# Final-batch tail: SiLU in one activation per feature block, output projection, residual add and store handed over chunk by chunk

A Trainium2 kernel in raw Bass, reviewed for correctness before it was run.

## The reference

~~~python
import numpy as np
import jax
import jax.numpy as jnp
def _softmax(x, axis=-1):
    return jax.nn.softmax(x, axis=axis)
def _gelu(x):
    return jax.nn.gelu(x, approximate=True)
def _silu(x):
    return jax.nn.silu(x)
def _sigmoid(x):
    return jax.nn.sigmoid(x)
def _layernorm(x, axis=-1, eps=1e-05):
    m = jnp.mean(x, axis=axis, keepdims=True)
    v = jnp.var(x, axis=axis, keepdims=True)
    return (x - m) / jnp.sqrt(v + eps)
def _scatter_add(tgt, idx, src, axis=0):
    return tgt.at[idx].add(src)
def _segment_sum(src, seg, n):
    return jax.ops.segment_sum(src, seg, n)
kernel_name = 'mk_cond_seq_d1_seqx_r4_3995c1'
def setup_inputs(seed: int=0):
    np.random.seed(seed)
    _w = jnp.asarray
    def _rec_inputs():
        import jax
        import jax.numpy as jnp
        _rk = jax.random.key(seed)
        x = 7.22e-05 + 1 * jax.random.normal(jax.random.fold_in(_rk, 1), (8, 512, 256), jnp.float32)
        _lenS = 512 - jax.random.randint(jax.random.fold_in(_rk, 7), (8,), 0, max(1, 512 // 4) + 1, jnp.int32)
        _lenS2 = 512 - jax.random.randint(jax.random.fold_in(_rk, 8), (8,), 0, max(1, 512 // 4) + 1, jnp.int32)
        cond_2048 = 0.00386106 + 1.00199 * jax.random.normal(jax.random.fold_in(_rk, 11), (8, 512), jnp.float32)
        _validS = jnp.arange(512)[None, :] < _lenS[:, None]
        _validS2 = jnp.arange(512)[None, :] < _lenS2[:, None]
        _causal = jnp.tril(jnp.ones((512, 512), dtype=bool))
        mask_BxS_ff1 = jnp.where(jnp.ones((8, 512), dtype=bool), 1.0, 0.0).astype(jnp.float32)
        return (x, cond_2048, mask_BxS_ff1)
    x, cond_2048, mask_BxS_ff1 = _rec_inputs()
    def _L0_cond_setup():
        import jax, jax.numpy as jnp
        import numpy as np
        B, T, D, H, TE = (8, 256, 256, 16, 512)
        LN_EPS = 1e-05
        def layer_norm(x, w, b):
            m = jnp.mean(x, axis=-1, keepdims=True)
            v = jnp.var(x, axis=-1, keepdims=True)
            return (x - m) / jnp.sqrt(v + LN_EPS) * w + b
        key = jax.random.key(seed)
        ks = jax.random.split(key, 8)
        s = lambda k, sh: jax.random.normal(k, sh, jnp.float32) * 0.02
        return dict(x=jax.random.normal(ks[0], (B, T, D), jnp.float32), emb=jax.random.normal(ks[1], (B, TE), jnp.float32), src_mask=jnp.ones((B, T), jnp.float32), norm_w=jnp.ones((D,), jnp.float32), norm_b=jnp.zeros((D,), jnp.float32), q_w=s(ks[2], (D, D)), q_b=jnp.zeros((D,), jnp.float32), k_w=s(ks[3], (D, D)), k_b=jnp.zeros((D,), jnp.float32), v_w=s(ks[4], (D, D)), v_b=jnp.zeros((D,), jnp.float32), emb_w=s(ks[5], (TE, 2 * D)), emb_b=jnp.zeros((2 * D,), jnp.float32), sb_norm_w=jnp.ones((D,), jnp.float32), sb_norm_b=jnp.zeros((D,), jnp.float32), out_w=s(ks[6], (D, D)), out_b=jnp.zeros((D,), jnp.float32))
    _L0_cond_all = _L0_cond_setup()
    _L0_cond_in = {k: v for k, v in _L0_cond_all.items() if k in ('norm_w', 'norm_b', 'q_w', 'q_b', 'k_w', 'k_b', 'v_w', 'v_b', 'emb_w', 'emb_b', 'sb_norm_w', 'sb_norm_b', 'out_w', 'out_b')}
    del _L0_cond_all
    return {'x': x, 'cond_2048': cond_2048, 'mask_BxS_ff1': mask_BxS_ff1, 'L0_cond_norm_w': _L0_cond_in['norm_w'], 'L0_cond_norm_b': _L0_cond_in['norm_b'], 'L0_cond_q_w': _L0_cond_in['q_w'], 'L0_cond_q_b': _L0_cond_in['q_b'], 'L0_cond_k_w': _L0_cond_in['k_w'], 'L0_cond_k_b': _L0_cond_in['k_b'], 'L0_cond_v_w': _L0_cond_in['v_w'], 'L0_cond_v_b': _L0_cond_in['v_b'], 'L0_cond_emb_w': _L0_cond_in['emb_w'], 'L0_cond_emb_b': _L0_cond_in['emb_b'], 'L0_cond_sb_norm_w': _L0_cond_in['sb_norm_w'], 'L0_cond_sb_norm_b': _L0_cond_in['sb_norm_b'], 'L0_cond_out_w': _L0_cond_in['out_w'], 'L0_cond_out_b': _L0_cond_in['out_b']}
def reference(x, cond_2048, mask_BxS_ff1, L0_cond_norm_w, L0_cond_norm_b, L0_cond_q_w, L0_cond_q_b, L0_cond_k_w, L0_cond_k_b, L0_cond_v_w, L0_cond_v_b, L0_cond_emb_w, L0_cond_emb_b, L0_cond_sb_norm_w, L0_cond_sb_norm_b, L0_cond_out_w, L0_cond_out_b):
    import jax
    import jax.numpy as jnp
    def _L0_cond_ref(x, emb, src_mask, norm_w, norm_b, q_w, q_b, k_w, k_b, v_w, v_b, emb_w, emb_b, sb_norm_w, sb_norm_b, out_w, out_b):
        import jax, jax.numpy as jnp
        import numpy as np
        B, T, D, H, TE = (8, 256, 256, 16, 512)
        LN_EPS = 1e-05
        def layer_norm(x, w, b):
            m = jnp.mean(x, axis=-1, keepdims=True)
            v = jnp.var(x, axis=-1, keepdims=True)
            return (x - m) / jnp.sqrt(v + LN_EPS) * w + b
        Bx, Tx, Dx = x.shape
        xn = layer_norm(x, norm_w, norm_b)
        q = (xn @ q_w + q_b).reshape(Bx, Tx, H, -1)
        k = (xn @ k_w + k_b).reshape(Bx, Tx, H, -1)
        att = jnp.einsum('bnhl,bmhl->bnmh', q, k)
        mask = src_mask.reshape(Bx, 1, Tx, 1)
        att = att + (1.0 - mask) * -1000000.0
        att = jax.nn.softmax(att, axis=2)
        v = ((xn @ v_w + v_b) * src_mask[:, :, None]).reshape(Bx, Tx, H, -1)
        y = jnp.einsum('bnmh,bmhl->bnhl', att, v).reshape(Bx, Tx, Dx)
        e = jax.nn.silu(emb) @ emb_w + emb_b
        scale, shift = jnp.split(e[:, None, :], 2, axis=2)
        h = layer_norm(y, sb_norm_w, sb_norm_b) * (1.0 + scale) + shift
        h = jax.nn.silu(h) @ out_w + out_b
        return x + h
    x = _L0_cond_ref(x, cond_2048, mask_BxS_ff1, L0_cond_norm_w, L0_cond_norm_b, L0_cond_q_w, L0_cond_q_b, L0_cond_k_w, L0_cond_k_b, L0_cond_v_w, L0_cond_v_b, L0_cond_emb_w, L0_cond_emb_b, L0_cond_sb_norm_w, L0_cond_sb_norm_b, L0_cond_out_w, L0_cond_out_b)
    return x
_drawn_inputs = setup_inputs
def setup_inputs(seed=0):
    import zlib
    import numpy as np
    out = dict(_drawn_inputs(seed))
    spreads = {'L0_cond_norm_w': (1.0, 0.6),
     'L0_cond_norm_b': (0.0, 0.272),
     'L0_cond_q_b': (0.0, 0.8),
     'L0_cond_k_b': (0.0, 2.0),
     'L0_cond_v_b': (0.0, 0.1),
     'L0_cond_emb_b': (0.0, 0.1),
     'L0_cond_sb_norm_w': (1.0, 0.2),
     'L0_cond_sb_norm_b': (0.0, 0.364),
     'L0_cond_out_b': (0.0, 0.1)}
    factors = {'L0_cond_q_w': 2.667}
    for name, (base, spread) in spreads.items():
        noise = np.random.default_rng([zlib.crc32(name.encode()), seed]).standard_normal(out[name].shape)
        drawn = base * np.exp(spread * noise) if base else spread * noise
        out[name] = jnp.asarray(drawn.astype(out[name].dtype))
    for name, factor in factors.items():
        out[name] = (out[name] * factor).astype(out[name].dtype)
    return out
~~~

## The kernel before

This version passed the check below.

Parts that the change does not touch are left out, as marked.

~~~python
from contextlib import ExitStack
import concourse.bass as bass
from concourse import mybir
F32 = mybir.dt.float32
BF16 = mybir.dt.bfloat16
ALU = mybir.AluOpType
ACT = mybir.ActivationFunctionType
AXIS_X = mybir.AxisListType.X
P = 128
B, T, D = 8, 512, 256
HEADS = 16
HD = D // HEADS
TE = 512
EPS = 1e-5
MASKED = 1000000.0
CH = T // P
KD = D // P
KE = TE // P
GH = 4
NG = HEADS // GH
GC = GH * HD
STEPS = NG * CH
UNITS = STEPS * GH
MAX_LEAD = 6
PAIRS = GH // 2
P_SLOTS = 4
ST_BANKS = 2
PARTS = 3
COPIES = PARTS + 1
HALF = P // 2
ROWS_PROD = 3 * HD
ROWS_MX = PARTS + ROWS_PROD
ROW_MAX = ROWS_MX
ROWS_ALL = HALF + ROWS_MX
VW = 32
X_DMAS = 2
QK_DMAS = 2 * KD + 2
V_DMAS = 2
EMB_DMAS = 9
OWN_DMAS = 6
REST_DMAS = 4
TWO_ONES = 1.0 + 0x3F80 / 2 ** 23
A, Z, AZ = (0,), (1,), (0, 1)
JOBS = {
# ... lines 45 to 50 left out
FIRST_JOBS = {1: ("xturn", 0, 1, AZ), 2: ("xturn", 1, 1, AZ), 3: ("proj", 0, 1, AZ), 5: ("vproj", 0, 1, AZ),
              6: ("proj", 1, 1, AZ), 7: ("vproj", 1, 1, AZ), 8: ("proj", 2, 1, AZ)}
SIDE = {1: ("yturn", 3, -1), 5: ("yturn", 0, 0), 7: ("hturn", 0, -1), 9: ("yturn", 1, 0),
        11: ("hturn", 1, -1), 13: ("yturn", 2, 0)}
LAST_JOBS = {0: ("proj", 3, 0, AZ), 9: ("outp", 0, -1, A), 10: ("outp", 0, -1, Z), 11: ("outp", 1, -1, A),
             12: ("outp", 1, -1, Z)}
LAST_SIDE = {1: ("yturn", 3, -1), 5: ("yturn", 0, 0), 6: ("hturn", 0, -1), 7: ("hturn", 1, -1),
             9: ("yturn", 1, 0), 13: ("yturn", 2, 0)}
LAST_LATE = {(1, 2): ("proj", 3, 0), (7, 2): ("hturn", 0, -1), (8, 2): ("hturn", 1, -1)}
WIDE_STEP = 11
TURNS = {2: 1, 6: 2, 10: 3, 14: 4}
TURN_OF = {3: 2, 0: 6, 1: 10, 2: 14}
LATE = {(1, 2): ("proj", 3, 0), (6, 1): ("proj", 0, 1), (8, 2): ("hturn", 0, -1), (10, 1): ("proj", 1, 1),
        (12, 2): ("hturn", 1, -1), (14, 1): ("proj", 2, 1)}
LATE_FIRST = {(11, 0): ("proj", 1, 1), (14, 1): ("proj", 2, 1)}
X_STAT = {(10, 2): (0,), (11, 0): (1,), (11, 2): (2,), (12, 0): (3,), (13, 0): (4,)}
Y_STAT = {(2, 2): (0,), (3, 0): (1,), (3, 2): (2,), (4, 0): (3, 4)}
X_STAT_FIRST = 5
TURN_STEP = 8
EMBEDDING = {13: (0,), 14: (1, 2), 15: (3,)}
EMBEDDING_LOADS = (0, 1, 2, 3, 5, 6, 7, 9, 10)
WARM_FIRST = {2: 5, 8: 4}
WARM_MASK = 12
WARM_MAX = {(0, 0): 3, (0, 1): 3, (1, 0): 3, (1, 1): 3, (2, 0): 3, (2, 1): 3, (3, 0): 3, (3, 1): 6,
            (4, 0): 3, (4, 1): 3, (5, 0): 3, (6, 0): 3}
WARM_LAST = 18
WARM_TAIL = 5
# ... lines 78 to 114 left out
def attention_layer(nc, x, cond, mask, norm_w, norm_b, q_w, q_b, k_w, k_b, v_w, v_b,
                    emb_w, emb_b, sb_w, sb_b, out_w, out_b, out):
    with ExitStack() as ctx:
        def sb(name, shape, dt=F32):
            return ctx.enter_context(nc.sbuf_tensor(name, shape, dt))
        def psum(name, shape, dt=F32):
            return ctx.enter_context(nc.psum_tensor(name, shape, dt))
        def sem(name):
            return ctx.enter_context(nc.semaphore(name))
# ... lines 124 to 171 left out
        v_rows = sb("v_rows", [P, CH, HEADS, VW])
        probs = sb("probs", [P, P_SLOTS, GH, T])
        y_t = sb("y_t", [P, T])
        y_recip = sb("y_recip", [P, CH, GH])
        y = sb("y", [P, CH, D])
        y_stats = sb("y_stats", [P, CH, 6])
        y_mv = sb("y_mv", [P, CH, 2])
        y_last_stats = sb("y_last_stats", [P, CH, 2, 6])
        y_negmean = sb("y_negmean", [P, CH])
        y_vareps = sb("y_vareps", [P, CH])
        y_rstd = sb("y_rstd", [P, CH])
        y_norm = sb("y_norm", [P, CH, D])
        h_tanh = sb("h_tanh", [P, KD, T])
        h_lin = sb("h_lin", [P, KD, T])
        h_t = sb("h_t", [P, KD, T])
        x_res = sb("x_res", [P, CH, D])
        out_sb = sb("out_sb", [P, CH, D])
        st_ps = [psum(f"st_ps{i}", [P, T]) for i in range(ST_BANKS)]
        mx_ps = [psum(f"mx_ps{i}", [P, 2, T]) for i in range(PAIRS)]
        pv_ps = psum("pv_ps", [P, T])
        job_ps = psum("job_ps", [P, T])
        qk_dram = nc.dram_tensor("qk_dram", (NG, COPIES, HD, 2 * GH, T), BF16, kind="Internal").ap()
        mask_dram = nc.dram_tensor("mask_dram", (B, PARTS, T), BF16, kind="Internal").ap()
        x_loaded = sem("x_loaded")
        res_loaded = sem("res_loaded")
        cond_loaded = sem("cond_loaded")
        mask_loaded = sem("mask_loaded")
        norm_loaded = sem("norm_loaded")
        qk_loaded = sem("qk_loaded")
        v_loaded = sem("v_loaded")
        mask_saved = sem("mask_saved")
# ... lines 203 to 212 left out
        tanh_ready = sem("tanh_ready")
        mask_turned = sem("mask_turned")
        mask_col_ready = sem("mask_col_ready")
        silu_ready = sem("silu_ready")
        cond_turned = sem("cond_turned")
        cond_ready = sem("cond_ready")
        emb_ready = sem("emb_ready")
        emb_loaded = sem("emb_loaded")
        maskp_ready = sem("maskp_ready")
        setup_chain = sem("setup_chain")
        pool_chain = sem("pool_chain")
        split_chain = sem("split_chain")
        setup_done = sem("setup_done")
        last_norm = [sem(f"last_norm{i}") for i in range(2)]
        last_turned = sem("last_turned")
        last_tanh = sem("last_tanh")
        last_lin = sem("last_lin")
        last_h = sem("last_h")
        max_ready = sem("max_ready")
        st_ready = sem("st_ready")
        pv_done = sem("pv_done")
        turned = {k: sem(f"{k}_done") for k in ("proj", "yturn", "cturn", "xturn", "hturn", "outp", "vproj")}
        max_done = sem("max_done")
        exp_done = sem("exp_done")
        full_ready = sem("full_ready")
        part0_ready = sem("part0_ready")
        rest_ready = sem("rest_ready")
        part1_ready = sem("part1_ready")
        part2_ready = sem("part2_ready")
        max_split = sem("max_split")
        xt_ready = sem("xt_ready")
        v_plain_ready = sem("v_plain_ready")
        v_biased_ready = sem("v_biased_ready")
        v_ready = sem("v_ready")
# ... lines 247 to 265 left out
        out_dram = out.rearrange("b (c p) f -> b p c f", p=P)
        def batch_of(view, batch):
            return view[bass.ds(batch, 1)].rearrange("a p c f -> (a p) c f")
        def emptied(kind, i, batch):
# ... lines 270 to 285 left out
            for back in range(t - 1, t - STEPS, -1):
                if isinstance(b, int) and b == 0 and back < 0:
                    return None
                job = job_at(b, back)
                if job and 1 in job[3]:
                    return emptied(*job[0:3])
            return None
        def run(engine, body, stop=B - 1):
            for b in (-1, 0, 1):
                body(b)
            with engine.Fori(2, stop) as b:
                body(b)
            for b in range(stop, B + 1):
                body(b)
        last_ps = [[mx_ps[i][:, k, :] for k in range(KD)] for i in range(2)]
        last_out = [job_ps, st_ps[1]]
        wide_ps = [st_ps[0][:, :], st_ps[1][:, :], mx_ps[1][:, 0, :], mx_ps[1][:, 1, :]]
        def st_bank(b, t, h):
            return wide_ps[h] if wide(b, t) else st_ps[h % ST_BANKS][:, :]
        def in_prologue(batch, i):
            return isinstance(batch, int) and batch == 0 and i < NG - 1
        def last_body(b):
            return isinstance(b, int) and b == B
        def copies(i, side, own, rest):
            heads = slice(side * GH + PAIRS * own, side * GH + PAIRS * (own + 1))
            of = qk_dram[i, rest:rest + PARTS, :, heads, :].rearrange("s l h t -> l s (h t)")
            return of if side == 0 else of[:, ::-1]
        def fill_rows(engine, i, half, own):
            at = HALF * half + PARTS
            heads = slice(PAIRS * own, PAIRS * (own + 1))
            filled = own_filled[i] if half == own else rest_filled[i]
# ... lines 317 to 330 left out
        def _(pe):
# ... lines 332 to 338 left out
            for c in range(CH):
                mm = pe.transpose(st_ps[0][:, c * B:(c + 1) * B], mask_in[:, c * P:(c + 1) * P], ident[0:B, 0:B])
            mm.then_inc(mask_turned, 1)
            keep_warm(pv_ps, WARM_MASK)
            def turn_cond():
                pe.wait_ge(silu_ready, 1)
                for k in range(KE):
                    mm = pe.transpose(st_ps[1][:, k * B:(k + 1) * B], cond_silu[:, k * P:(k + 1) * P], ident[0:B, 0:B])
                mm.then_inc(cond_turned, 1)
            def embedding(m):
                if m == 0:
# ... lines 350 to 352 left out
                for k in range(KE):
                    mm = pe.matmul(job_ps[:, m * B:(m + 1) * B], w_e[:, k, m * P:(m + 1) * P], cond_t[:, k, :],
                                   start=(k == 0), stop=(k == KE - 1))
                mm.then_inc(emb_ready, 1)
            def max_quad(b, t):
                ahead = t + MAX_LEAD
# ... lines 359 to 386 left out
            def max_turn(b, t):
# ... lines 388 to 390 left out
                pe.wait_ge(max_done, PAIRS * CH * (NG * d + i + 1))
                pe.transpose(mx_ps[1][0:GH * CH, 0, 0:P], negmax[:, i % 2, :], ident[:, :]).then_inc(turned["cturn"], 1)
            def st_unit(b, t, h):
                if not exists(b):
# ... lines 395 to 410 left out
                pe.matmul(st_bank(b, t, h), k_rows[0:ROWS_ALL, g, h, c * P:(c + 1) * P],
                          q_rows[0:ROWS_ALL, g, h, :], start=True, stop=True).then_inc(st_ready, 1)
            def pv_step(b, t):
                b, t = (b, t - 1) if t else (b - 1, STEPS - 1)
# ... lines 415 to 421 left out
                for h in range(GH):
                    mm = pe.matmul(pv_ps[VW * h:VW * (h + 1), :], v_rows[:, c, g * GH + h, :], probs[:, t % P_SLOTS, h, :],
                                   start=(c == 0), stop=(c == CH - 1), tile_position=(0, VW * h), skip_group_check=True)
                mm.then_inc(pv_done, 1)
            def last_rows():
                keep_warm(st_ps[0], WARM_LAST)
                for half in range(2):
                    pe.wait_ge(last_norm[half], 2)
                    for k in range(KD):
                        for c in range(2):
                            mm = pe.transpose(last_ps[half][k][:, c * P:(c + 1) * P],
                                              y_norm[:, 2 * half + c, k * P:(k + 1) * P], ident[:, :])
                        mm.then_inc(last_turned, 1)
                keep_warm(st_ps[0], WARM_TAIL)
                for half in range(2):
                    pe.wait_ge(last_h, half + 1)
                    for c in range(2):
                        tok = (2 * half + c) * P
                        for k in range(KD):
                            mm = pe.matmul(last_out[half][:, c * D:(c + 1) * D], h_t[:, k, tok:tok + P], w_o[:, k, :],
                                           start=(k == 0), stop=(k == KD - 1))
                    mm.then_inc(turned["outp"], 1)
            def job(t, b):
                if not job_at(b, t):
                    return
                kind, i, d, halves = job_at(b, t)
                ps, freed = job_bank(kind, i, b), bank_freed(t, b)
                if freed:
                    wait(pe, *freed)
                if isinstance(b, int) and b == 1 and t == 0:
                    pe.wait_ge(setup_chain, 6 + 2 * KD)
                if kind == "proj":
                    if isinstance(d, int) and d == 0 and i == 0:
                        pe.wait_ge(qk_loaded, QK_DMAS * 16)
                    pe.wait_ge(xt_ready, KD * (d + 1))
                    for k in halves:
                        mm = pe.matmul(ps, w_qk[:, k, i, :], x_norm_t[:, k, :], start=(k == 0), stop=(k == KD - 1))
# ... lines 459 to 471 left out
                else:
                    pe.wait_ge(h_ready, KD * (d + 1))
                    for c in halves:
                        tok = (2 * i + c) * P
# ... lines 476 to 478 left out
                if 1 in halves:
                    mm.then_inc(turned[kind], 1)
            def side(t, b):
                if not side_at(b, t):
# ... lines 483 to 499 left out
                else:
                    pe.wait_ge(y_norm_ready, CH * (d + 1))
                    for c in range(CH):
                        mm = pe.transpose(ps[:, c * P:(c + 1) * P], y_norm[:, c, i * P:(i + 1) * P], ident[:, :])
                mm.then_inc(turned[kind], 1)
            def body(b):
                for t in range(STEPS):
# ... lines 507 to 530 left out
        def _(act):
# ... lines 532 to 542 left out
            def read_job(b, t, half):
# ... lines 544 to 547 left out
                if kind == "proj" and half == 1:
# ... lines 549 to 553 left out
                    act.activation(qk_parts[:, 0, :], ps, ACT.Identity,
                                   bias=qkb_col[:, i:i + 1]).then_inc(part0_ready, 1)
                elif half == 1:
                    return
                elif kind == "proj":
                    act.wait_ge(turned["proj"], NG * d + i + 1)
                    wait(act, rest_ready, NG * d + i)
                    act.activation(qk_full[:, :], ps, ACT.Identity, bias=qkb_col[:, i:i + 1]).then_inc(full_ready, 1)
                elif kind == "xturn":
                    act.wait_ge(turned["xturn"], KD * d + i + 1)
                    wait(act, turned["proj"], NG * d)
                    act.activation(x_norm_t[:, i, :], ps, ACT.Identity, bias=nb_col[:, i:i + 1],
                                   scale=nw_col[:, i:i + 1]).then_inc(xt_ready, 1)
                elif kind == "vproj":
                    act.wait_ge(turned["vproj"], 2 * d + i + 1)
                    wait(act, v_biased_ready, NG * d)
                    act.copy(v_plain[:, 2 * i:2 * i + 2, :], ps.rearrange("p (c f) -> p c f", f=D)
                             ).then_inc(v_plain_ready, 1)
            def read_side(b, t, half):
# ... lines 573 to 575 left out
                if half == 0:
                    act.wait_ge(turned["hturn"], KD * d + i + 1)
                    act.wait_ge(mod_ready, d + 1)
                    wait(act, h_ready, KD * d)
                    act.activation(h_lin[:, i, :], mx_ps[0][:, 0, :], ACT.Identity, bias=mod_now[:, 1, i:i + 1],
                                   scale=mod_now[:, 0, i:i + 1]).then_inc(h_lin_ready, 1)
                else:
                    act.wait_ge(h_lin_ready, KD * d + i + 1)
                    act.activation(h_tanh[:, i, :], h_lin[:, i, :], ACT.Tanh).then_inc(h_tanh_ready, 1)
            def fill_half(i):
                if i == 0:
# ... lines 587 to 603 left out
            def yt_copy(b, t):
# ... lines 605 to 608 left out
                act.wait_ge(pv_done, STEPS * b + CH * (g + 1))
                wait(act, turned["yturn"], NG * b + g)
                act.copy(y_t[:, :], pv_ps[:, :]).then_inc(yt_ready, 1)
            def body(b):
# ... lines 613 to 615 left out
                    read_job(b, t - 1, 1)
                    read_side(b, t - 1, 1)
                    if t % CH == 0:
                        yt_copy(b, t)
                    if isinstance(b, int) and b == 0 and t in EMBEDDING_LOADS:
                        load_embedding(EMBEDDING_LOADS.index(t))
                    exp_unit(b, t, 2)
                    exp_unit(b, t, 3)
                    read_job(b, t, 0)
                    read_side(b, t, 0)
                if isinstance(b, int) and b == -1:
                    place_first_max()
                if last_body(b):
                    last_rows()
            def last_rows():
                act.wait_ge(mod_ready, B)
                act.wait_ge(h_ready, KD * (B - 1))
                for half in range(2):
                    at = half * 2 * P
                    for k in range(KD):
                        act.wait_ge(last_turned, KD * half + k + 1)
                        if k == 1:
                            act.wait_ge(last_lin, KD * half + 1)
                        act.activation(h_tanh[:, k, at:at + 2 * P], last_ps[half][k][:, 0:2 * P], ACT.Tanh,
                                       bias=mod_now[:, 1, k:k + 1], scale=mod_now[:, 0, k:k + 1]).then_inc(last_tanh, 1)
            run(act, body)
        @block.vector
        def _(dve):
            dve.memset(warm_in[:, :].bitcast(F32), 0.0).then_inc(warm_ready, 1)
            dve.memset(k_rows[0:HALF + P // 4, 0:NG // 2, :, :].bitcast(F32), TWO_ONES).then_inc(k_preset, 1)
            def mask_rows():
                dve.wait_ge(mask_loaded, 16)
                dve.tensor_scalar(mask_bias[:, :], mask_in[:, :], -1.0, MASKED, ALU.add, ALU.mult).then_inc(setup_chain, 1)
                dve.wait_ge(setup_chain, 1)
                dve.tensor_copy(mask_parts[:, 0, :], mask_bias[:, :]).then_inc(setup_chain, 1)
                dve.wait_ge(setup_chain, 2)
                dve.tensor_tensor(mask_rest[:, 0, :], mask_bias[:, :], mask_parts[:, 0, :], ALU.subtract).then_inc(setup_chain, 1)
                dve.wait_ge(setup_chain, 3)
                dve.tensor_copy(mask_parts[:, 1, :], mask_rest[:, 0, :]).then_inc(setup_chain, 1)
                dve.wait_ge(setup_chain, 4)
# ... lines 656 to 661 left out
            def silu_of_cond():
# ... lines 663 to 665 left out
                dve.wait_ge(setup_chain, 6)
                dve.tensor_scalar(cond_silu[:, :], cond_tanh[:, :], 0.5, None, ALU.mult).then_inc(silu_ready, 1)
            def first_parts():
                dve.wait_ge(part0_ready, 1)
# ... lines 670 to 674 left out
            def read_embedding():
                dve.wait_ge(emb_ready, 2 * KD)
                for m in range(2 * KD):
                    dve.tensor_scalar(emb_t[:, m, :], job_ps[:, m * B:(m + 1) * B], eb_col[:, m:m + 1],
                                      1.0 if m < KD else 0.0, ALU.add, ALU.add).then_inc(setup_chain, 1)
            def mix_embedding():
                dve.wait_ge(setup_chain, 6 + 2 * KD)
                for k in range(KD):
                    dve.tensor_scalar(mod_full[:, 0, k, :], emb_t[:, k, :], sbw_col[:, k:k + 1], None, ALU.mult)
                    dve.scalar_tensor_tensor(mod_full[:, 1, k, :], emb_t[:, k, :], sbb_col[:, k:k + 1], emb_t[:, KD + k, :],
                                             ALU.mult, ALU.add).then_inc(setup_chain, 1)
                dve.wait_ge(setup_chain, 6 + 3 * KD)
                dve.tensor_scalar(mod_half[:, :, :, :], mod_full[:, :, :, :], 0.5, None, ALU.mult).then_inc(setup_done, 1)
            def max_pair(b, t, j):
                ahead = t + MAX_LEAD
# ... lines 690 to 693 left out
                if c == 0 and j == 0:
                    wait(dve, turned["cturn"], NG * mb + g - 1)
                dve.wait_ge(max_ready, 2 * (PAIRS * (STEPS * mb + step) + j + 1))
                by_pair = negmax[:, g % 2, :].rearrange("p (a j c) -> p a j c", a=2, c=CH)
                dve.tensor_reduce(by_pair[:, :, j, c], mx_ps[j][:, :, :], AXIS_X, ALU.max, negate=True).then_inc(max_done, 1)
            def stats(src, raw, c, ready):
                dve.bn_stats(raw[:, c, :], src[:, c, :]).then_inc(ready, 1)
            def moments(raw, mv, negmean, vareps, bn, ready, d):
# ... lines 702 to 706 left out
                dve.tensor_scalar(negmean[:, :], mv[:, :, 0], -1.0, None, ALU.mult)
                dve.tensor_scalar(vareps[:, :], mv[:, :, 1], EPS, None, ALU.add).then_inc(ready, 1)
            def half_norm(src, dst, negmean, rstd, rstd_ready, norm_ready, d):
                dve.wait_ge(rstd_ready, d + 1)
                for c in range(1, CH):
                    dve.tensor_scalar(dst[:, c, :], src[:, c, :], negmean[:, c:c + 1], rstd[:, c:c + 1],
                                      ALU.add, ALU.mult).then_inc(norm_ready, 1)
            def split_max(b, t):
                if not turn_at(b, t):
                    return
                i, d = turn_at(b, t)
                ps, n = mx_ps[1][0:GH * CH, 0, 0:P], NG * d + i
                dve.wait_ge(turned["cturn"], n + 1)
                if not isinstance(d, int) or n >= 2:
                    lap, slot = (d, i - 2) if i >= 2 else (d - 1, i - 2 + NG)
# ... lines 722 to 726 left out
            def read_job(b, t):
                if side_at(b, t) and side_at(b, t)[0] == "yturn":
                    _, i, d = side_at(b, t)
                    by_head = mx_ps[0][:, 0, :].rearrange("p (c h w) -> p c h w", h=GH, w=VW)
                    dve.wait_ge(turned["yturn"], NG * d + i + 1)
                    wait(dve, y_ready, NG * d + i)
                    dve.reciprocal(y_recip[:, :, :], by_head[:, :, :, HD]).then_inc(recip_ready, 1)
                    dve.wait_ge(recip_ready, NG * d + i + 1)
                    wait(dve, y_norm_ready, CH * d)
                    dve.tensor_tensor(y[:, :, i * GC:(i + 1) * GC].rearrange("p c (h l) -> p c h l", l=HD),
                                      by_head[:, :, :, 0:HD],
                                      y_recip[:, :, :].unsqueeze(3).broadcast_to((P, CH, GH, HD)),
                                      ALU.mult).then_inc(y_ready, 1)
                if job_at(b, t) and job_at(b, t)[0] == "outp" and 1 in job_at(b, t)[3]:
                    _, i, d, _ = job_at(b, t)
                    dve.wait_ge(turned["outp"], 2 * d + i + 1)
                    dve.wait_ge(res_ready, d + 1)
                    wait(dve, out_saved, 2 * 16 * d)
                    dve.tensor_tensor(out_sb[:, 2 * i:2 * i + 2, :], job_ps[:, :].rearrange("p (c f) -> p c f", f=D),
                                      x_res[:, 2 * i:2 * i + 2, :], ALU.add).then_inc(out_ready, 1)
            def late_job(b, t, place):
                if not late_at(b, t, place):
# ... lines 749 to 755 left out
                elif kind == "hturn":
                    dve.wait_ge(h_tanh_ready, KD * d + i + 1)
                    wait(dve, turned["outp"], 2 * d)
                    dve.scalar_tensor_tensor(h_t[:, i, :], h_tanh[:, i, :], 1.0, h_lin[:, i, :], ALU.add, ALU.mult
                                             ).then_inc(h_ready, 1)
            def x_stat(d, at):
                if at == 0:
                    dve.wait_ge(x_loaded, X_DMAS * 16 * (d + 1))
# ... lines 764 to 766 left out
                else:
                    moments(x_stats, x_mv, x_negmean, x_vareps, x_bn, x_stat_ready, d)
            def y_stat(d, at):
                if at == 0:
                    dve.wait_ge(y_ready, NG * (d + 1))
# ... lines 772 to 787 left out
            def last_stats(part):
                dve.wait_ge(y_ready, NG * (B - 1) + NG - 1 + part)
                first, stop = ((0, D - GC), (D - GC, D))[part]
                for c in range(CH):
                    dve.bn_stats(y_last_stats[:, c, part, :], y[:, c, first:stop]).then_inc(y_bn, 1)
            def last_rows():
                done = 2 * CH * (B - 1)
                dve.wait_ge(y_bn, done + 2 * CH)
                dve.memset(spacer[:, :], 0.0)
                for c in range(CH):
                    dve.bn_aggr(y_mv[:, c, :], y_last_stats[:, c, :, :].rearrange("p a s -> p (a s)")).then_inc(y_bn, 1)
                dve.wait_ge(y_bn, done + 3 * CH)
                dve.tensor_scalar(y_negmean[:, :], y_mv[:, :, 0], -1.0, None, ALU.mult)
                dve.tensor_scalar(y_vareps[:, :], y_mv[:, :, 1], EPS, None, ALU.add).then_inc(y_stat_ready, 1)
                dve.wait_ge(y_rstd_ready, B)
                dve.wait_ge(turned["hturn"], KD * (B - 1))
                for half in range(2):
                    c = 2 * half + 1
                    dve.tensor_scalar(y_norm[:, c, :], y[:, c, :], y_negmean[:, c:c + 1], y_rstd[:, c:c + 1],
                                      ALU.add, ALU.mult).then_inc(last_norm[half], 1)
                dve.wait_ge(mod_ready, B)
                dve.wait_ge(turned["outp"], 2 * (B - 1))
                for half in range(2):
                    at = half * 2 * P
                    dve.wait_ge(last_turned, KD * half + KD)
                    for k in (1, 0):
                        if k == 0:
                            dve.wait_ge(last_tanh, KD * half + 1)
                        dve.tensor_scalar(h_lin[:, k, at:at + 2 * P], last_ps[half][k][:, 0:2 * P], mod_now[:, 0, k:k + 1],
                                          mod_now[:, 1, k:k + 1], ALU.mult, ALU.add).then_inc(last_lin, 1)
                    dve.wait_ge(last_tanh, KD * half + KD)
                    dve.wait_ge(last_lin, KD * half + KD)
                    dve.scalar_tensor_tensor(h_t[:, :, at:at + 2 * P], h_tanh[:, :, at:at + 2 * P], 1.0,
                                             h_lin[:, :, at:at + 2 * P], ALU.add, ALU.mult).then_inc(last_h, 1)
                dve.wait_ge(res_ready, B)
                dve.wait_ge(out_saved, 2 * 16 * (B - 1))
                for half in range(2):
                    dve.wait_ge(turned["outp"], 2 * (B - 1) + half + 1)
                    dve.tensor_tensor(out_sb[:, 2 * half:2 * half + 2, :], last_out[half][:, :].rearrange("p (c f) -> p c f", f=D),
                                      x_res[:, 2 * half:2 * half + 2, :], ALU.add).then_inc(out_ready, 1)
            def body(b):
                if isinstance(b, int) and b == -1:
                    for at in range(CH + 1):
                        x_stat(0, at)
                    half_norm(x_in, x_norm, x_negmean, x_rstd, x_rstd_ready, x_norm_ready, 0)
                    mask_rows()
                    dve.memset(k_rows[0:HALF + P // 4, NG // 2:NG, :, :].bitcast(F32), TWO_ONES).then_inc(k_preset, 1)
                    first_parts()
                    silu_of_cond()
                for t in range(STEPS):
                    if t == 0 and isinstance(b, int) and b == 1:
                        read_embedding()
                    read_job(b, t - 1)
                    late_job(b, t, 0)
                    stats_at(b, t, 0)
# ... lines 843 to 851 left out
                    if t == TURN_STEP - 1 and isinstance(b, int) and b == -1:
                        dve.wait_ge(cond_turned, 1)
                        dve.tensor_copy(cond_t[:, :, :], st_ps[1][:, 0:KE * B].rearrange("p (k b) -> p k b", b=B)).then_inc(cond_ready, 1)
                    if last_body(b) and 0 < t < 3:
                        last_stats(t - 1)
# ... lines 857 to 860 left out
        def _(pool):
# ... lines 862 to 867 left out
            pool.wait_ge(consts_ready, 1)
            def preset_q(first):
                groups, done = slice(first, first + 2), 3 * first // 2
                pool.memset(q_rows[0:HALF + P // 4, groups, :, :].bitcast(F32), 0.0).then_inc(q_preset, 1)
# ... lines 872 to 885 left out
            def root(vareps, rstd, stat_ready, rstd_ready, d):
                pool.wait_ge(stat_ready, d + 1)
                pool.tensor_tensor(rstd[:, :], vareps[:, :], exponent[:, :], ALU.pow).then_inc(rstd_ready, 1)
            def scale(src, dst, negmean, rstd, rstd_ready, norm_ready, d, chunks):
                wait_apart(pool, consts_ready, rstd_ready, d + 1)
                for c in range(chunks):
                    pool.tensor_scalar(dst[:, c, :], src[:, c, :], negmean[:, c:c + 1], rstd[:, c:c + 1],
                                       ALU.add, ALU.mult).then_inc(norm_ready, 1)
            def last_norms():
                pool.wait_ge(y_stat_ready, B)
                pool.tensor_tensor(y_rstd[:, :], y_vareps[:, :], exponent[:, :], ALU.pow).then_inc(y_rstd_ready, 1)
                pool.wait_ge(y_rstd_ready, B)
                for half in range(2):
                    c = 2 * half
                    pool.tensor_scalar(y_norm[:, c, :], y[:, c, :], y_negmean[:, c:c + 1], y_rstd[:, c:c + 1],
                                       ALU.add, ALU.mult).then_inc(last_norm[half], 1)
            def take_rest(b, i, db):
                if not exists(b + db):
# ... lines 904 to 988 left out
        def _(sp):
            def load_x(d):
                for c in range(X_DMAS):
                    sp.dma_start(x_in[:, 2 * c:2 * c + 2, :], batch_of(x_dram, d)[:, 2 * c:2 * c + 2, :]).then_inc(x_loaded, 16)
            load_x(0)
            with nc.allow_non_contiguous_dma(reason="small vectors, once"):
                for dst, src in ((nb_col, norm_b), (nw_col, norm_w)):
                    sp.dma_start(dst[:, :], src.rearrange("(k p) -> p k", p=P)).then_inc(norm_loaded, 16)
                sp.dma_start(cond_in[:, :], cond[:, :]).then_inc(cond_loaded, 16)
                sp.dma_start(mask_in[:, :], mask[:, :]).then_inc(mask_loaded, 16)
                loads = [(w_qk[:, k, :, n * GC:(n + 1) * GC], w[k * P:(k + 1) * P, :].rearrange("p (g c) -> p g c", c=GC))
                         for k in range(KD) for n, w in enumerate((q_w, k_w))]
# ... lines 1001 to 1003 left out
                for dst, src in loads:
                    sp.dma_start(dst, src).then_inc(qk_loaded, 16)
                sp.dma_start(w_v[:, :, :], v_w.rearrange("(k p) n -> p k n", p=P)).then_inc(v_loaded, 16)
                sp.dma_start(vb_row[:, :], v_b.rearrange("(a n) -> a n", a=1).broadcast_to((P, D))).then_inc(v_loaded, 16)
            sp.wait_ge(x_norm_ready, CH)
            load_x(1)
            sp.wait_ge(maskp_ready, 1)
            sp.dma_start(mask_dram[:, :, :], mask_parts[:, :, :]).then_inc(mask_saved, 16)
            def spread(b, i, db):
                d, n = b + db, NG * (b + db) + i
                def save(copy, part, ready):
                    sp.wait_ge(ready, n + 1)
                    sp.dma_start(qk_dram[i, copy].rearrange("l h t -> h l t"), qk_parts[:, part, :]
                                 ).then_inc(rest_saved if copy == PARTS else copies_saved, 16)
# ... lines 1018 to 1022 left out
                if exists(d):
                    save(2, 1, part1_ready)
                    save(3, 2, part2_ready)
                    if first and i == 0:
                        sp.wait_ge(mask_saved, 16)
                        sp.wait_ge(q_preset, 3)
                        sp.wait_ge(k_preset, 1)
                    if first and i == 2:
                        sp.wait_ge(k_preset, 2)
                        sp.wait_ge(q_preset, 6)
                    for half in range(2):
                        sp.dma_start(k_rows[HALF * half:HALF * half + PARTS, i, PAIRS * half:PAIRS * (half + 1), :],
# ... lines 1035 to 1038 left out
            def place_max(b, i):
                if not turn_at(b, TURN_OF[i]):
                    return
                g, d = turn_at(b, TURN_OF[i])
                sp.wait_ge(max_split, NG * d + g + 1)
                for part in range(1 if isinstance(d, int) and d == 0 and g == 0 else 2):
                    sp.dma_start(max_row(g, part), max_parts[:, g % 2, part:part + 1, :]).then_inc(max_filled[g], 16)
            def body(b):
                if exists(b - 1):
                    wait_apart(sp, maskp_ready, out_ready, 2 * (b - 1))
                    sp.dma_start(x_res[:, :, :], batch_of(x_dram, b - 1)).then_inc(res_loaded, 16)
                spread(b, 3, 0)
                spread(b, 0, 1)
                if exists(b + 2) and not (isinstance(b, int) and b == -1):
                    wait_apart(sp, maskp_ready, x_norm_ready, CH * (b + 2))
                    load_x(b + 2)
                spread(b, 1, 1)
                spread(b, 2, 1)
                for i in range(2):
                    if exists(b - 1):
                        wait_apart(sp, maskp_ready, out_ready, 2 * (b - 1) + i + 1)
                        sp.dma_start(batch_of(out_dram, b - 1)[:, 2 * i:2 * i + 2, :], out_sb[:, 2 * i:2 * i + 2, :]
                                     ).then_inc(out_saved, 16)
            run(sp, body, B - 2)
            sp.wait_ge(out_saved, 2 * 16 * B)
_INS = ["x", "cond_2048", "mask_BxS_ff1", "L0_cond_norm_w", "L0_cond_norm_b", "L0_cond_q_w", "L0_cond_q_b",
        "L0_cond_k_w", "L0_cond_k_b", "L0_cond_v_w", "L0_cond_v_b", "L0_cond_emb_w", "L0_cond_emb_b",
        "L0_cond_sb_norm_w", "L0_cond_sb_norm_b", "L0_cond_out_w", "L0_cond_out_b"]
def kernel(**inputs):
    import numpy as _np
    import concourse.bacc as _bacc
    from concourse import mybir as _mybir
    from concourse.bass_utils import run_bass_kernel_spmd as _run
    nc = _bacc.Bacc("TRN2", target_bir_lowering=False, num_devices=1)
    arrays, args = {}, []
    for name in _INS:
        a = _np.ascontiguousarray(inputs[name])
        arrays[f"in_{name}"] = a
        args.append(nc.dram_tensor(f"in_{name}", a.shape, _mybir.dt.from_np(a.dtype), kind="ExternalInput").ap())
    args.append(nc.dram_tensor("out_0", (B, T, D), F32, kind="ExternalOutput").ap())
# ... lines 1079 to 1082 left out
~~~

## The change

The tail after the last batch is a serial chain, and this version shortens it. The tanh/linear/combine sequence shared by ACT and DVE becomes one `ACT.Silu` per feature block. It reads the transposed rows from PSUM, takes scale and bias from `mod_full`, and has its table loaded early by a one-column activation. The output projection starts on each `h_t` block as soon as it is ready, and each 128-row chunk is signalled and added to the residual separately, with SP and ACT sharing the stores.

~~~diff
--- before.py
+++ after.py
@@ -183,8 +183,9 @@
         y_norm = sb("y_norm", [P, CH, D])
         h_tanh = sb("h_tanh", [P, KD, T])
         h_lin = sb("h_lin", [P, KD, T])
         h_t = sb("h_t", [P, KD, T])
+        last_warm = sb("last_warm", [P, 1])
         x_res = sb("x_res", [P, CH, D])
         out_sb = sb("out_sb", [P, CH, D])
         st_ps = [psum(f"st_ps{i}", [P, T]) for i in range(ST_BANKS)]
         mx_ps = [psum(f"mx_ps{i}", [P, 2, T]) for i in range(PAIRS)]
@@ -224,11 +225,11 @@
         split_chain = sem("split_chain")
         setup_done = sem("setup_done")
         last_norm = [sem(f"last_norm{i}") for i in range(2)]
         last_turned = sem("last_turned")
-        last_tanh = sem("last_tanh")
-        last_lin = sem("last_lin")
         last_h = sem("last_h")
+        last_chunk = sem("last_chunk")
+        last_out = sem("last_out")
         max_ready = sem("max_ready")
         st_ready = sem("st_ready")
         pv_done = sem("pv_done")
         turned = {k: sem(f"{k}_done") for k in ("proj", "yturn", "cturn", "xturn", "hturn", "outp", "vproj")}
@@ -297,9 +298,9 @@
                 body(b)
             for b in range(stop, B + 1):
                 body(b)
         last_ps = [[mx_ps[i][:, k, :] for k in range(KD)] for i in range(2)]
-        last_out = [job_ps, st_ps[1]]
+        last_out_ps = [job_ps, st_ps[1]]
         wide_ps = [st_ps[0][:, :], st_ps[1][:, :], mx_ps[1][:, 0, :], mx_ps[1][:, 1, :]]
         def st_bank(b, t, h):
             return wide_ps[h] if wide(b, t) else st_ps[h % ST_BANKS][:, :]
         def in_prologue(batch, i):
@@ -433,15 +434,16 @@
                                               y_norm[:, 2 * half + c, k * P:(k + 1) * P], ident[:, :])
                         mm.then_inc(last_turned, 1)
                 keep_warm(st_ps[0], WARM_TAIL)
                 for half in range(2):
-                    pe.wait_ge(last_h, half + 1)
-                    for c in range(2):
-                        tok = (2 * half + c) * P
-                        for k in range(KD):
-                            mm = pe.matmul(last_out[half][:, c * D:(c + 1) * D], h_t[:, k, tok:tok + P], w_o[:, k, :],
-                                           start=(k == 0), stop=(k == KD - 1))
-                    mm.then_inc(turned["outp"], 1)
+                    for k in range(KD):
+                        pe.wait_ge(last_h, KD * half + k + 1)
+                        for c in range(2):
+                            tok = (2 * half + c) * P
+                            mm = pe.matmul(last_out_ps[half][:, c * D:(c + 1) * D], h_t[:, k, tok:tok + P], w_o[:, k, :],
+                                           start=(k == 0), stop=(k == KD - 1), skip_group_check=True)
+                            if k == KD - 1:
+                                mm.then_inc(last_chunk, 1)
             def job(t, b):
                 if not job_at(b, t):
                     return
                 kind, i, d, halves = job_at(b, t)
@@ -627,18 +629,18 @@
                     place_first_max()
                 if last_body(b):
                     last_rows()
             def last_rows():
-                act.wait_ge(mod_ready, B)
-                act.wait_ge(h_ready, KD * (B - 1))
+                act.activation(last_warm[:, :], eb_col[:, 0:1], ACT.Silu)
+                act.wait_ge(turned["outp"], 2 * (B - 1))
                 for half in range(2):
                     at = half * 2 * P
                     for k in range(KD):
                         act.wait_ge(last_turned, KD * half + k + 1)
-                        if k == 1:
-                            act.wait_ge(last_lin, KD * half + 1)
-                        act.activation(h_tanh[:, k, at:at + 2 * P], last_ps[half][k][:, 0:2 * P], ACT.Tanh,
-                                       bias=mod_now[:, 1, k:k + 1], scale=mod_now[:, 0, k:k + 1]).then_inc(last_tanh, 1)
+                        act.activation(h_t[:, k, at:at + 2 * P], last_ps[half][k][:, 0:2 * P], ACT.Silu,
+                                       bias=mod_full[:, 1, k, B - 1:B], scale=mod_full[:, 0, k, B - 1:B]).then_inc(last_h, 1)
+                act.wait_ge(last_out, CH)
+                act.dma_start(batch_of(out_dram, B - 1)[:, CH - 1:CH, :], out_sb[:, CH - 1:CH, :]).then_inc(out_saved, 16)
             run(act, body)
         @block.vector
         def _(dve):
             dve.memset(warm_in[:, :].bitcast(F32), 0.0).then_inc(warm_ready, 1)
@@ -804,28 +806,14 @@
                 for half in range(2):
                     c = 2 * half + 1
                     dve.tensor_scalar(y_norm[:, c, :], y[:, c, :], y_negmean[:, c:c + 1], y_rstd[:, c:c + 1],
                                       ALU.add, ALU.mult).then_inc(last_norm[half], 1)
-                dve.wait_ge(mod_ready, B)
-                dve.wait_ge(turned["outp"], 2 * (B - 1))
-                for half in range(2):
-                    at = half * 2 * P
-                    dve.wait_ge(last_turned, KD * half + KD)
-                    for k in (1, 0):
-                        if k == 0:
-                            dve.wait_ge(last_tanh, KD * half + 1)
-                        dve.tensor_scalar(h_lin[:, k, at:at + 2 * P], last_ps[half][k][:, 0:2 * P], mod_now[:, 0, k:k + 1],
-                                          mod_now[:, 1, k:k + 1], ALU.mult, ALU.add).then_inc(last_lin, 1)
-                    dve.wait_ge(last_tanh, KD * half + KD)
-                    dve.wait_ge(last_lin, KD * half + KD)
-                    dve.scalar_tensor_tensor(h_t[:, :, at:at + 2 * P], h_tanh[:, :, at:at + 2 * P], 1.0,
-                                             h_lin[:, :, at:at + 2 * P], ALU.add, ALU.mult).then_inc(last_h, 1)
                 dve.wait_ge(res_ready, B)
                 dve.wait_ge(out_saved, 2 * 16 * (B - 1))
-                for half in range(2):
-                    dve.wait_ge(turned["outp"], 2 * (B - 1) + half + 1)
-                    dve.tensor_tensor(out_sb[:, 2 * half:2 * half + 2, :], last_out[half][:, :].rearrange("p (c f) -> p c f", f=D),
-                                      x_res[:, 2 * half:2 * half + 2, :], ALU.add).then_inc(out_ready, 1)
+                for c in range(CH):
+                    dve.wait_ge(last_chunk, c + 1)
+                    dve.tensor_tensor(out_sb[:, c, :], last_out_ps[c // 2][:, c % 2 * D:(c % 2 + 1) * D], x_res[:, c, :],
+                                      ALU.add).then_inc(last_out, 1)
             def body(b):
                 if isinstance(b, int) and b == -1:
                     for at in range(CH + 1):
                         x_stat(0, at)
@@ -1054,14 +1042,17 @@
                     load_x(b + 2)
                 spread(b, 1, 1)
                 spread(b, 2, 1)
                 for i in range(2):
-                    if exists(b - 1):
+                    if exists(b - 1) and not last_body(b):
                         wait_apart(sp, maskp_ready, out_ready, 2 * (b - 1) + i + 1)
                         sp.dma_start(batch_of(out_dram, b - 1)[:, 2 * i:2 * i + 2, :], out_sb[:, 2 * i:2 * i + 2, :]
                                      ).then_inc(out_saved, 16)
             run(sp, body, B - 2)
-            sp.wait_ge(out_saved, 2 * 16 * B)
+            for first, stop in ((0, 2), (2, 3)):
+                sp.wait_ge(last_out, stop)
+                sp.dma_start(batch_of(out_dram, B - 1)[:, first:stop, :], out_sb[:, first:stop, :]).then_inc(out_saved, 16)
+            sp.wait_ge(out_saved, 2 * 16 * B + 16)
 _INS = ["x", "cond_2048", "mask_BxS_ff1", "L0_cond_norm_w", "L0_cond_norm_b", "L0_cond_q_w", "L0_cond_q_b",
         "L0_cond_k_w", "L0_cond_k_b", "L0_cond_v_w", "L0_cond_v_b", "L0_cond_emb_w", "L0_cond_emb_b",
         "L0_cond_sb_norm_w", "L0_cond_sb_norm_b", "L0_cond_out_w", "L0_cond_out_b"]
 def kernel(**inputs):
~~~

## The check

The check is the build for the chip, then a run in the instruction-level simulator with its race detector on. The run must end, and the outputs must be finite and agree with the reference within bounds. The ways it can end:

A. it passes
B. a data race: two accesses to the same memory (SBUF, PSUM or DRAM) that nothing orders, a PSUM bank conflict among them
C. a semaphore race: a wait that different increments can meet, or an increment or clear that is not ordered with a wait and can change what the wait sees
D. deadlock or hang: instructions wait on each other for ever, whether the build finds the cycle, the simulator stops, or the run times out
E. NaN or inf turns up in an output or on the way
F. wrong values: finite, but they differ from the reference by more than the check allows
G. a read of memory that was never written or still holds another tile's data, or an access out of bounds
H. the build refuses the kernel: no space, an operand or instruction that the hardware rules do not allow, or a check of the builder such as low-precision accumulation
I. the chip stops the program with an error

## The review, before the run

**Highest risk: `last_out_ps[half]`, one PSUM bank per half.**
`job_ps` and `st_ps[1]` are `[P, T]` fp32, which is 2 KiB or exactly one bank. Chunk c=0 uses columns 0–255 and c=1 uses 256–511.

PE now issues, per half: (k0,c0), (k0,c1), (k1,c0) with an increment, (k1,c1) with an increment. DVE does `dve.wait_ge(last_chunk, c + 1)` and then reads `last_out_ps[c // 2][:, c % 2 * D:...]`.

At `last_chunk` = 1 DVE may read columns 0–255 of `job_ps`. PE is meanwhile writing columns 256–511 of that bank with (k1,c1), on all 128 partitions. No wait orders the two, and the matmul is issued directly behind the one that signals. The same happens for chunk 2 in `st_ps[1]`.

The Trainium skill's PSUM page says two engines on one bank and quadrant collide even at disjoint columns. The old code signalled once per half, after both chunks. It also made ACT and DVE take the `last_ps` banks in turn through `last_tanh` and `last_lin`. Both safeguards are gone, and only the second is unneeded now that ACT is the sole reader there.

**Second fault in the same loop: written-bits.**
Both chunks open with `start=(k == 0)` before either closes. By the same page, a start clears the written-bits of the whole bank over the quadrants it writes. So (k0,c1) clears the bits set by (k0,c0). Then (k1,c0) with start false overwrites instead of adding.

Chunks 0 and 2 of batch 7 would hold only feature block 1's product. `skip_group_check=True` silences the check without changing this. In `pv_step` the flag is harmless, because each head has its own 32-partition quadrant.

With `out_w` near 0.02, the missing 128-term sum is roughly 0.1 per element on 256 rows. That is finite but wrong, and is seen only at the final comparison. An unordered bank access would stop the run earlier.

**Counts.**
- `last_h`: ACT increments 4 times; PE waits for 1 to 4. Safe.
- `last_chunk`: 4 increments in chunk order; DVE waits for 1 to 4. Safe.
- `last_out`: 4 increments; SP waits for 2 and 3, ACT for 4. Safe.
- `out_saved`: batches 0–6 give 2·16·7 = 224. Two SP stores and one ACT store add 48, making 272 = 2·16·8 + 16, the final wait. The DVE wait for 224 precedes any new store. Safe.
- `turned["outp"]` stops at 14, which is what ACT waits for. SP skips the old batch-7 store through `not last_body(b)`, so nobody waits for `out_ready` 15 or 16. No deadlock found.

**Buffer reuse.**
- `h_t`: ACT waits for `turned["outp"]` ≥ 14, so PE has finished reading batch 6. DVE's earlier writes come before that through `h_ready`.
- `job_ps`: DVE's batch-6 read comes before `last_norm`, which PE awaits before its transposes. `last_h` orders ACT's earlier reads of `job_ps` and `st_ps[1]`.
- `last_ps`: each block is its own bank, and `last_turned` fires after both transposes into it.
- `out_sb` and `x_res`: covered by the waits on `out_saved` and `res_ready`.
- The stores cover chunks 0–1, 2 and 3, which are disjoint in DRAM.
- `mod_full` and `eb_col`: written or loaded once during setup. ACT's earlier `mod_ready` waits should order it after them, though the pool code is not shown.

**Numerics and build.**
`mod_full` holds the unhalved scale and shift, so `Silu(scale*x + bias)` equals the old `(tanh(z/2)+1)*(z/2)`. The `B - 1:B` slices are `[P, 1]`. Precedence in `c % 2 * D` is right. Renaming the list to `last_out_ps` avoids a clash with the new semaphore. Silu is used nowhere else in the shown code, so simulator support is a small doubt.

**Least trust:** the PE loop with k outside c over one bank, together with its per-chunk increment. It has an unordered PE write against a DVE read, and behind that a lost partial sum.

A 4%, B 53%, C 2%, D 2%, E 1%, F 34%, G 1%, H 3%, I 0%
Forecast: B

## The result

The version failed with a data race.

~~~text
PsumBankConflict: PSUM bank conflict (core 0): DVE READ(job_ps) and the earlier PE WRITE(job_ps) both use PSUM bank 7, partitions 0-31, and nothing orders them: the earlier instruction is PE instruction #2127 and engine DVE is only synchronized with PE instructions through #2126. Two engines may not access one 2048-byte PSUM bank within the same 32-partition quadrant at the same time, reads included and whether or not their bytes overlap (here partitions 0-127 on PE and 0-127 on DVE): the bank is one single-ported RAM per partition and the hardware does not arbitrate. On trn2 the NEFF runs to completion and NRT reports TRAINIUM_NC_ERROR_TYPE_PSUM_COLLISION (NRT_EXEC_COMPLETED_WITH_ERR, code 1004), a colliding read can return corrupted data and a colliding Activation or DVE write is mostly dropped; measured for every pairing of a PE write, an Activation read or write and a DVE read or write in one block, clean across quadrants and across banks. Order the two with a semaphore wait, or put them on different banks. (neuron-cc's scheduler fences such pairs, in a pass concourse does not run; Tile serializes the accesses to each PSUM bank.)
Prior Instruction I-2258 :  PE Matmult out=[dt.float32@job_ps_set+256:[[512, 128], [1, 256]]] in=[dt.float32@w_o_set+256:[[512, 128], [1, 256]], dt.float32@h_t_set+640:[[1024, 128], [1, 128]]] start_tensor_calc=False stop_tensor_calc=True tile_size=(128, 128) tile_position=(0, 0)  update:S[last_chunk]++1
Current Instruction I-4415 : DVE TensorTensor wait:S[last_chunk]>=1 out=[dt.float32@out_sb_set:[[1024, 128], [1, 256]]] in=[dt.float32@job_ps_set:[[512, 128], [1, 256]], dt.float32@x_res_set:[[1024, 128], [1, 256]]] op=AluOpType.add  update:S[last_out]++1
~~~

## The repair

A later version passed the same check. Against the failing version:

~~~diff
--- before.py
+++ after.py
@@ -293,19 +293,19 @@
             return None
         def run(engine, body, stop=B - 1):
             for b in (-1, 0, 1):
                 body(b)
             with engine.Fori(2, stop) as b:
                 body(b)
             for b in range(stop, B + 1):
                 body(b)
         last_ps = [[mx_ps[i][:, k, :] for k in range(KD)] for i in range(2)]
-        last_out_ps = [job_ps, st_ps[1]]
+        last_out_ps = [job_ps, st_ps[1], st_ps[0], pv_ps]
         wide_ps = [st_ps[0][:, :], st_ps[1][:, :], mx_ps[1][:, 0, :], mx_ps[1][:, 1, :]]
         def st_bank(b, t, h):
             return wide_ps[h] if wide(b, t) else st_ps[h % ST_BANKS][:, :]
         def in_prologue(batch, i):
             return isinstance(batch, int) and batch == 0 and i < NG - 1
         def last_body(b):
             return isinstance(b, int) and b == B
         def copies(i, side, own, rest):
             heads = slice(side * GH + PAIRS * own, side * GH + PAIRS * (own + 1))
@@ -433,20 +433,20 @@
                             mm = pe.transpose(last_ps[half][k][:, c * P:(c + 1) * P],
                                               y_norm[:, 2 * half + c, k * P:(k + 1) * P], ident[:, :])
                         mm.then_inc(last_turned, 1)
                 keep_warm(st_ps[0], WARM_TAIL)
                 for half in range(2):
                     for k in range(KD):
                         pe.wait_ge(last_h, KD * half + k + 1)
                         for c in range(2):
                             tok = (2 * half + c) * P
-                            mm = pe.matmul(last_out_ps[half][:, c * D:(c + 1) * D], h_t[:, k, tok:tok + P], w_o[:, k, :],
-                                           start=(k == 0), stop=(k == KD - 1), skip_group_check=True)
+                            mm = pe.matmul(last_out_ps[2 * half + c][:, 0:D], h_t[:, k, tok:tok + P], w_o[:, k, :],
+                                           start=(k == 0), stop=(k == KD - 1))
                             if k == KD - 1:
                                 mm.then_inc(last_chunk, 1)
             def job(t, b):
                 if not job_at(b, t):
                     return
                 kind, i, d, halves = job_at(b, t)
                 ps, freed = job_bank(kind, i, b), bank_freed(t, b)
                 if freed:
                     wait(pe, *freed)
@@ -805,19 +805,19 @@
                 dve.wait_ge(turned["hturn"], KD * (B - 1))
                 for half in range(2):
                     c = 2 * half + 1
                     dve.tensor_scalar(y_norm[:, c, :], y[:, c, :], y_negmean[:, c:c + 1], y_rstd[:, c:c + 1],
                                       ALU.add, ALU.mult).then_inc(last_norm[half], 1)
                 dve.wait_ge(res_ready, B)
                 dve.wait_ge(out_saved, 2 * 16 * (B - 1))
                 for c in range(CH):
                     dve.wait_ge(last_chunk, c + 1)
-                    dve.tensor_tensor(out_sb[:, c, :], last_out_ps[c // 2][:, c % 2 * D:(c % 2 + 1) * D], x_res[:, c, :],
+                    dve.tensor_tensor(out_sb[:, c, :], last_out_ps[c][:, 0:D], x_res[:, c, :],
                                       ALU.add).then_inc(last_out, 1)
             def body(b):
                 if isinstance(b, int) and b == -1:
                     for at in range(CH + 1):
                         x_stat(0, at)
                     half_norm(x_in, x_norm, x_negmean, x_rstd, x_rstd_ready, x_norm_ready, 0)
                     mask_rows()
                     dve.memset(k_rows[0:HALF + P // 4, NG // 2:NG, :, :].bitcast(F32), TWO_ONES).then_inc(k_preset, 1)
                     first_parts()
~~~

## Which parts matter

Each of these was run through the same check:

- only the part of the repair at lines 302 to 302 (from `last_out_ps = [job_ps, st_ps[1]]`) of the failing version: failed with a data race, as before
- only the part of the repair at lines 442 to 443 (from `mm = pe.matmul(last_out_ps[half][:, c * D:(c + 1) * D], h_t[:, k, tok:`) of the failing version: was refused by the build ("IndexError: list index out of range /   line 531, in _: run(pe, body) /   line 300, in run: body(b)")
- only the part of the repair at lines 814 to 814 (from `dve.tensor_tensor(out_sb[:, c, :], last_out_ps[c // 2][:, c % 2 * D:(c`) of the failing version: was refused by the build ("IndexError: list index out of range /   line 847, in _: run(dve, body, B - 2) /   line 300, in run: body(b)")
- the repair without its part at lines 302 to 302 (from `last_out_ps = [job_ps, st_ps[1]]`) of the failing version: was refused by the build ("IndexError: list index out of range /   line 531, in _: run(pe, body) /   line 300, in run: body(b)")
- the repair without its part at lines 442 to 443 (from `mm = pe.matmul(last_out_ps[half][:, c * D:(c + 1) * D], h_t[:, k, tok:`) of the failing version: failed with a data race, as before
- the repair without its part at lines 814 to 814 (from `dve.tensor_tensor(out_sb[:, c, :], last_out_ps[c // 2][:, c % 2 * D:(c`) of the failing version: gave wrong values ("output 0 (8, 512, 256): relative error 1.365e+00 (under 2e-2 is asked for); farthest at (7, 490, 124): -28.234525680541992 for 0.06126362830400467")

## Why

**The fault.** In `last_rows` on PE, the new loop puts `k` outside `c`. Both chunks of a half still share one PSUM bank:

`mm = pe.matmul(last_out_ps[half][:, c * D:(c + 1) * D], h_t[:, k, tok:tok + P], w_o[:, k, :],`

Each chunk signals by itself through `mm.then_inc(last_chunk, 1)`. DVE waits per chunk with `dve.wait_ge(last_chunk, c + 1)`, then reads `last_out_ps[c // 2][:, c % 2 * D:(c % 2 + 1) * D]`.

For half 0 the PE order is (k0,c0), (k0,c1), (k1,c0), (k1,c1). The third raises `last_chunk` to 1. That releases DVE for chunk 0, columns 0–255 of `job_ps`. The fourth still has to write columns 256–511 of the same bank, and DVE has no wait for it.

The tool's two instructions fit this count. The PE matmul writes `job_ps_set+256` from `h_t_set+640`. Offset 640 is k·T + tok = 512 + 128, so k=1, c=1, half 0. The DVE add has `wait:S[last_chunk]>=1` and reads `job_ps_set` from column 0. DVE is synchronized only through PE #2126, and the conflicting write is #2127. Disjoint columns do not help, because the conflict is judged by bank and 32-partition quadrant.

**The earlier version.** It also kept two chunks in one bank. It incremented once per half, after both chunks were finished, so DVE never read a bank that PE was still filling.

**The repair.** Three parts work together.
- `last_out_ps = [job_ps, st_ps[1], st_ps[0], pv_ps]` gives four banks, one per chunk.
- The matmul writes `last_out_ps[2 * half + c][:, 0:D]`.
- DVE reads `last_out_ps[c][:, 0:D]`.

After `last_chunk` reaches 1, PE's next write goes to `st_ps[1]` while DVE reads `job_ps`. The per-chunk signal now covers the whole use of its bank. This cures the race and does not merely quiet the check.

**What the part runs show.**
- The list alone races as before, since indices 0 and 1 are unchanged.
- The matmul part alone or the DVE part alone is refused with an `IndexError`, because index 2 does not exist in a two-entry list. The repair without the list fails in the same way.
- The repair without the matmul part still races: PE keeps both chunks of a half in one bank.
- The repair without the DVE part has no race but gives wrong values. DVE then looks for chunk 3 in columns 256–511 of `st_ps[1]`, where PE no longer puts it. The farthest element, row 490, lies in chunk 3 (490 // 128 = 3).

So separating the writes removes the conflict, the list makes that possible, and the DVE line keeps the reader in step. The Silu activation, the split stores and the new `out_saved` total are unchanged in the passing version.

**What is not settled.** A second defect sits in the same loop. By the Trainium skill's PSUM page, a starting matmul clears the written-bits of the whole bank on its quadrants. So (k0,c1) would make (k1,c0) overwrite chunk 0's first product instead of adding to it. `skip_group_check=True` would not change that. No run isolates this. The race stopped the failing version first, and the wrong values above come from reading the wrong place. One bank per chunk removes this defect too, and the repair drops the flag in the same part; the effect of the flag alone is not run. Delaying the increment until both chunks are done should stop the race, but by that page it would leave the lost sum (not run).

## On a chip

Yes, it can do harm on a chip. The tool message and the Trainium skill's PSUM page both say that a PE write against a DVE access in one bank and quadrant is not arbitrated: the run ends with code 1004 and the read can return corrupted data, if the two overlap in time. By the same page the overlapping start flags would also lose part of the sums for chunks 0 and 2 with no error raised, which no run here shows.

## The review in hindsight

The review was right, and it named the pair of instructions that the tool reported. The deciding step was to write out the PE order for one half with its increments and ask what PE still had to do when the first increment arrived: "At `last_chunk` = 1 DVE may read columns 0–255 of `job_ps`. PE is meanwhile writing columns 256–511 of that bank with (k1,c1)". It then judged the overlap by bank and quadrant, not by column, which closed off the defence that the bytes are disjoint.

It also compared with the old loop and saw that the single increment per half had been a safeguard.

It kept the two faults in one loop apart and settled the letter by asking which would be met first: an unordered access stops the run, and a lost partial sum shows only at the final comparison. The lost sum remains an argument from the page, since no run isolates it. The doubt about simulator support for Silu is closed by the repaired version, which uses the same activation and passes.

## What to carry to other kernels

When a completion signal is moved from a group of matmuls to each member, check that each member owns its PSUM bank: a reader released early can collide with the next write to that bank in the same quadrant, even at other columns. List the producer's instructions in order and mark what it still writes to the bank after each increment. When a loop swap opens two accumulation groups in one bank and quadrant, check the start flags as well, because by the PSUM page a second start clears the first group's written-bits. When the layout of an output changes, change writer and reader together; the run with the bank list and the writer changed but not the reader reported no race and gave wrong values.
